# A change to a kernel

A Trainium2 kernel in Tile. Each change is traced through the code before it is run; then its result is given, and at the end why.

## The inputs

From the reference program:

~~~python
kernel_name = 'mk_hybrid_d1_jaxref_r8_484a71'
~~~

The reference program's inputs, by name, type and shape:

~~~text
L0_attn_a_x: float32 [4, 256, 512]
L0_attn_a_w_attn: float32 [1536, 512]
L0_attn_a_w_proj: float32 [512, 512]
L0_attn_a_adapter_wte: float32 [10, 512]
L0_attn_a_gating: float32 [1]
L0_attn_b_in_proj_w: float32 [18560, 512]
L0_attn_b_conv_w: float32 [10240, 1, 4]
L0_attn_b_conv_b: float32 [10240]
L0_attn_b_dt_bias: float32 [128]
L0_attn_b_A_log: float32 [128]
L0_attn_b_D: float32 [128]
L0_attn_b_norm_w: float32 [8192]
L0_attn_b_out_w: float32 [512, 8192]
L0_ffn_weight: float32 [512, 512]
L0_ffn_bias: float32 [512]
L0_ffn_centroids: float32 [64, 512]
L0_ffn_assignments: int32 [512]
~~~

## The kernel

This version passes the check below. Parts that the changes do not touch are left out, as marked.

~~~python
from contextlib import ExitStack
import numpy as np
import concourse.bass as bass
import concourse.tile as tile
# ... lines 5 to 10 stand in the diff
AX = mybir.AxisListType
PSUM = bass.MemoryType.PSUM
DRAM = bass.MemoryType.DRAM
P = 128
B, L, C = 4, 256, 512
NT = B * L
TT = NT // P
KC = C // P
NH, HD = 32, 16
NA = 10
H, PD, N, G = 128, 64, 128, 8
INTER = H * PD
NB = INTER // P
GB = NB // G
NCL = 64
EPS = 1e-5
COLS = {}
_at = 0
for _name, _w in (
    ("ident", 128), ("tri", 384), ("neg", 128), ("fold", 128), ("dup", 128),
    ("rq", 256), ("rk", 256), ("bdk", 4), ("bdv", 128), ("idx", 1),
):
    COLS[_name] = (_at, _at + _w)
    _at += _w
NCOL = _at
NCOL_KEEP = COLS["tri"][1]
def constants():
    c = np.zeros((P, NCOL), np.float32)
    def put(name, v):
# ... lines 40 to 47 stand in the diff
    put("dup", (slot & (r[:, None] % 32 == r[None, :] % 16)).astype(np.float32))
    theta = (
        np.float32(1.0)
        / np.float32(10000.0) ** (np.arange(0, HD, 2, dtype=np.float32) / np.float32(HD))
    ).astype(np.float32)
    angle = np.outer(np.arange(L, dtype=np.float32), theta).astype(np.float32)
    cos, sin = np.cos(angle).T, np.sin(angle).T
    table = np.tile(np.concatenate([cos, cos, -sin, sin], 0), (4, 1)).astype(np.float32)
    put("rq", table * np.float32(0.25))
    put("rk", table)
    put("bdk", (r[:, None] // 32 == np.arange(4)[None, :]).astype(np.float32))
    put("bdv", (np.arange(80)[:, None] // NA == r[None, :] // HD).astype(np.float32))
    put("idx", r[:, None].astype(np.float32))
    return c
@with_exitstack
def hybrid_kernel(
    ctx: ExitStack,
    tc: tile.TileContext,
    x_in, cst, wq, wk, wv, wte, wproj, gating,
    win, wdt, wout, nw, cw, cb, dskip, dtb, alog,
    ffw, ffb, cent, asg, out,
):
# ... lines 70 to 79 stand in the diff
        load(x[:, t, :], xv[:, t, :])
    load(con, cst[:, :NCOL_KEEP])
    ident = con[:, : COLS["ident"][1]]
# ... lines 83 to 97 stand in the diff
            ts = range(half * 4, half * 4 + 4)
            hs = slice(half * 4, half * 4 + 4)
            for t in ts:
                st = ln.tile([P, 6], F32, name="st")
                nc.vector.bn_stats(st, x[:, t, :])
                nc.vector.bn_aggr(mv[:, t, :], st)
            nc.scalar.activation(rstd[:, hs], mv[:, hs, 1], AF.Sqrt, bias=eps)
            nc.vector.reciprocal(rstd[:, hs], rstd[:, hs])
            for t in ts:
                xn = ln.tile([P, C], F32, name="xn")
                nc.vector.tensor_scalar(
                    xn, x[:, t, :], mv[:, t, 0:1], rstd[:, t : t + 1], ALU.subtract, ALU.mult
                )
# ... lines 111 to 117 stand in the diff
            w1 = pool("a_w", 1)
            wk_ = pool("a_qkv", 1)
            p2 = pool("a2", 2)
            p3 = pool("a3", 3)
            ps = pool("a_m", 2, space=PSUM)
            ps_s = pool("a_s", 3, space=PSUM)
            ps_t = pool("a_t", 2, space=PSUM)
            ps_y = pool("a_y", 1, space=PSUM)
            acon = w1.tile([P, NCOL - NCOL_KEEP], F32, name="acon")
            load(acon, cst[:, NCOL_KEEP:])
            col = lambda name: acon[:, COLS[name][0] - NCOL_KEEP : COLS[name][1] - NCOL_KEEP]
            wq_s = w1.tile([P, KC, 2 * C], F32, name="wq_s")
            wk_s = w1.tile([P, KC, 2 * C], F32, name="wk_s")
            wv_s = w1.tile([P, KC, C], F32, name="wv_s")
            wp_s = w1.tile([P, KC, C], F32, name="wp_s")
            wte_s = w1.tile([P, KC, 80], F32, name="wte_s")
            gate_s = w1.tile([P, 1], F32, name="gate_s")
            load(wte_s, wte)
            load(wk_s, wk)
            load(wv_s, wv)
# ... lines 138 to 151 stand in the diff
                    nc.tensor.matmul(
                        pk[:, blk, :], wk_s[:, k, blk * P : (blk + 1) * P], wte_s[:, k, :NA],
                        start=(k == 0), stop=(k == KC - 1),
                    )
            ak = w1.tile([P, 8, NA], F32, name="ak")
            nc.vector.tensor_copy(ak, pk)
            pk2 = ps.tile([P, 8, NA], F32, name="pk2", tag="m")
            nc.tensor.matmul(
                pk2.rearrange("p b a -> p (b a)"), col("dup"), ak.rearrange("p b a -> p (b a)"),
                start=True, stop=True,
            )
            akbd = w1.tile([P, 8, 4, NA], F32, name="akbd")
            nc.vector.tensor_copy(ak, pk2)
            nc.vector.tensor_tensor(
                akbd,
                ak.unsqueeze(2).to_broadcast([P, 8, 4, NA]),
                col("bdk").unsqueeze(1).unsqueeze(3).to_broadcast([P, 8, 4, NA]),
                ALU.mult,
            )
            pv = ps.tile([80, C], F32, name="pv", tag="m")
            for k in range(KC):
                nc.tensor.matmul(
                    pv, wte_s[:, k, :], wv_s[:, k, :], start=(k == 0), stop=(k == KC - 1)
                )
            avbd = w1.tile([80, 4, P], F32, name="avbd")
            nc.vector.tensor_tensor(
                avbd,
                pv.rearrange("p (s c) -> p s c", s=4),
# ... lines 180 to 186 stand in the diff
                toks = slice(hb * 512, hb * 512 + 512)
                qs = wk_.tile([P, 8, 512], F32, name="qs")
                kr = wk_.tile([P, 8, 512], F32, name="kr")
                v = wk_.tile([P, 4, C], F32, name="v")
                for blk in range(8):
                    pq = ps.tile([P, 512], F32, name="pq", tag="m")
                    for k in range(KC):
                        nc.tensor.matmul(
                            pq, wk_s[:, k, blk * P : (blk + 1) * P], xnT[:, k, toks],
                            start=(k == 0), stop=(k == KC - 1),
                        )
                    kc = p2.tile([P, 512], F32, name="kc")
                    nc.vector.tensor_tensor(
                        kc.rearrange("p (b t) -> p b t", b=2),
                        pq.rearrange("p (b t) -> p b t", b=2), rk, ALU.mult,
                    )
                    pq = ps.tile([P, 512], F32, name="pq", tag="m")
                    for k in range(KC):
                        nc.tensor.matmul(
                            pq, wq_s[:, k, blk * P : (blk + 1) * P], xnT[:, k, toks],
                            start=(k == 0), stop=(k == KC - 1),
                        )
                    nc.vector.tensor_tensor(
                        qs[:, blk, :].rearrange("p (b t) -> p b t", b=2),
                        pq.rearrange("p (b t) -> p b t", b=2), rq, ALU.mult,
                    )
                    pf = ps.tile([P, 512], F32, name="pf", tag="m")
                    nc.tensor.matmul(pf, col("fold"), kc, start=True, stop=True)
                    nc.scalar.copy(kr[:, blk, :], pf)
                for tt in range(4):
                    t = hb * 4 + tt
                    pq = ps.tile([P, 512], F32, name="pq", tag="m")
                    for k in range(KC):
                        nc.tensor.matmul(
                            pq, xnT[:, k, t * P : (t + 1) * P], wv_s[:, k, :],
                            start=(k == 0), stop=(k == KC - 1),
                        )
                    nc.scalar.copy(v[:, tt, :], pq)
                state = {}
                def begin(tt):
                    pa = ps.tile([P, NH, NA], F32, name="pa", tag="m")
# ... lines 228 to 234 left out
                    nm = p2.tile([P, NH], F32, name="nm")
                    nc.vector.tensor_reduce(nm, pa, AX.X, ALU.max, negate=True)
                    ea = p2.tile([P, NH, NA], F32, name="ea")
                    nc.vector.tensor_tensor(
                        ea, pa, nm.unsqueeze(2).to_broadcast([P, NH, NA]), ALU.add
                    )
                    nc.scalar.activation(ea, ea, AF.Exp, scale=float(4.0 / np.sqrt(np.float32(C))))
                    sa = p2.tile([P, NH], F32, name="sa")
                    nc.vector.tensor_reduce(sa, ea, AX.X, ALU.add)
                    nc.vector.reciprocal(sa, sa)
                    nc.vector.tensor_scalar(sa, sa, gate_s, None, ALU.mult)
                    nc.vector.tensor_tensor(
                        ea, ea, sa.unsqueeze(2).to_broadcast([P, NH, NA]), ALU.mult
                    )
                    pt = ps.tile([80, 4, P], F32, name="pt", tag="m")
# ... lines 250 to 255 left out
                    rs = p2.tile([P, NH], F32, name="rs")
                    state[tt] = {"paT": paT, "rs": rs}
                def scores(tt, heads):
                    b, it = divmod(tt, 2)
                    n = P * (it + 1)
                    nh = len(heads)
                    sc = ps_s.tile([P, nh, n], F32, name="sc", tag="sc")
                    for u, h in enumerate(heads):
                        blk, s = divmod(h, 4)
                        rows = slice(32 * s, 32 * s + 32)
                        nc.tensor.matmul(
                            sc[:, u, :],
                            qs[rows, blk, tt * P : (tt + 1) * P],
                            kr[rows, blk, b * L : b * L + n],
                            start=True, stop=True,
                        )
                    nc.vector.tensor_tensor(
                        sc[:, :, n - P :], sc[:, :, n - P :],
                        col("neg").unsqueeze(1).to_broadcast([P, nh, P]), ALU.add,
                    )
                    nm = p3.tile([P, nh], F32, name="nmx", tag="nmx")
                    nc.vector.tensor_reduce(nm, sc, AX.X, ALU.max, negate=True)
                    e = p3.tile([P, nh, n], F32, name="e", tag="e")
                    rs = state[tt]["rs"]
                    for u, h in enumerate(heads):
                        nc.scalar.activation(
                            e[:, u, :], sc[:, u, :], AF.Exp, bias=nm[:, u : u + 1],
                            accum_out=rs[:, h : h + 1],
                        )
                    return e
# ... lines 286 to 297 left out
                def weigh(tt, heads, eT, first):
                    b, it = divmod(tt, 2)
                    if first:
                        state[tt]["y"] = ps_y.tile([P, C], F32, name="py", tag="py")
                    py = state[tt]["y"]
                    for u, h in enumerate(heads):
                        for jt in range(it + 1):
                            nc.tensor.matmul(
                                py[:, h * HD : (h + 1) * HD],
# ... lines 307 to 310 left out
                def end(tt):
                    t = hb * 4 + tt
                    st = state.pop(tt)
                    ry = p2.tile([P, NH], F32, name="ry")
                    nc.vector.reciprocal(ry, st["rs"])
                    y = p2.tile([P, C], F32, name="y")
                    nc.vector.tensor_tensor(
                        y.rearrange("p (h d) -> p h d", h=NH),
                        st["y"].rearrange("p (h d) -> p h d", h=NH),
                        ry.unsqueeze(2).to_broadcast([P, NH, HD]), ALU.mult,
                    )
                    pa = ps.tile([P, C], F32, name="pya", tag="m")
# ... lines 323 to 327 left out
                    nc.vector.tensor_tensor(y, y, pa, ALU.add)
                    tr = ps.tile([P, KC, P], F32, name="tr", tag="m")
                    for k in range(KC):
                        nc.tensor.transpose(tr[:, k, :], y[:, k * P : (k + 1) * P], ident)
                    yT = p2.tile([P, KC, P], F32, name="yT")
                    nc.scalar.copy(yT, tr)
                    po = ps.tile([P, C], F32, name="po", tag="m")
                    for k in range(KC):
                        nc.tensor.matmul(
                            po, yT[:, k, :], wp_s[:, k, :], start=(k == 0), stop=(k == KC - 1)
                        )
                    nc.vector.tensor_tensor(x[:, t, :], x[:, t, :], po, ALU.add)
                todo = []
                for tt in range(4):
# ... lines 342 to 345 left out
                    for i, heads in enumerate(sets):
                        todo.append((tt, heads, i == 0, i == len(sets) - 1))
                es_, eTs = {}, {}
                for i in range(len(todo) + 3):
                    if i < len(todo):
                        tt, heads, first, last = todo[i]
                        if first:
                            begin(tt)
                        es_[i] = scores(tt, heads)
                    if 2 <= i < len(todo) + 2:
                        tt, heads, first, last = todo[i - 2]
                        eTs[i - 2] = turn(tt, heads, es_.pop(i - 2))
                    if i >= 3:
                        tt, heads, first, last = todo[i - 3]
                        weigh(tt, heads, eTs.pop(i - 3), first)
                        if last:
                            end(tt)
    def ffn(final):
        with ExitStack() as es:
            pool = lambda name, bufs, **kw: es.enter_context(tc.tile_pool(name=name, bufs=bufs, **kw))
            w1 = pool("f1", 1)
            p2 = pool("f2", 2)
# ... lines 368 to 374 stand in the diff
            cnt = ps_c.tile([NCL, P], F32, name="cnt", tag="cnt")
# ... lines 376 to 390 stand in the diff
                e = p2.tile([P, NCL], F32, name="fe")
                se = p2.tile([P, 1], F32, name="fse")
                nc.scalar.activation(e, pl, AF.Exp, bias=nm, scale=10.0, accum_out=se)
                nc.vector.reciprocal(se, se)
                nc.vector.tensor_scalar(hits[:, t, :], e, se, 0.01, ALU.mult, ALU.is_gt)
                nc.vector.tensor_reduce(qsel[:, t : t + 1], hits[:, t, :], AX.X, ALU.max)
                nc.vector.tensor_tensor(dense[:, t, :], pd, ffb_s, ALU.add)
            for t in range(TT):
                nc.tensor.matmul(
                    cnt, hits[:, t, :], ones, start=(t == 0), stop=(t == TT - 1)
                )
            csel = w1.tile([NCL, P], F32, name="csel")
            nc.vector.tensor_scalar(csel, cnt, 0.5, None, ALU.is_gt)
            pr = ps.tile([P, C], F32, name="pr", tag="m")
            nc.tensor.matmul(pr, csel, onehot, start=True, stop=True)
            rsel = w1.tile([P, C], F32, name="rsel")
            nc.vector.tensor_copy(rsel, pr)
            ov = out.rearrange("(t p) c -> p t c", p=P)
            for t in range(TT):
                nc.vector.scalar_tensor_tensor(
                    dense[:, t, :], dense[:, t, :], qsel[:, t : t + 1], rsel, ALU.mult, ALU.mult
                )
                if final:
                    nc.vector.tensor_tensor(dense[:, t, :], x[:, t, :], dense[:, t, :], ALU.add)
                    load(ov[:, t, :], dense[:, t, :])
                else:
                    nc.gpsimd.tensor_tensor(x[:, t, :], x[:, t, :], dense[:, t, :], ALU.add)
    def mixer():
# ... lines 419 to 446 stand in the diff
            cw_s = w1.tile([P, NB + 2 * G, 4], F32, name="cw_s")
            load(cw_s, cw)
            cb_s = w1.tile([P, NB + 2 * G], F32, name="cb_s")
            load(cb_s, cb)
            nw_s = w1.tile([P, NB], F32, name="nw_s")
# ... lines 452 to 471 stand in the diff
                nc.vector.scalar_tensor_tensor(e, v, -1.0, v, ALU.mult, ALU.min)
                nc.scalar.activation(e, e, AF.Exp)
                lg = dp.tile([P, NT], F32, name="dl")
                nc.scalar.activation(lg, e, AF.Ln, bias=ones[:, 0:1])
                s = dp.tile([P, NT], F32, name="dsr")
                nc.vector.tensor_scalar(s, e, 1.0 / 3.0, -0.5, ALU.mult, ALU.add)
                nc.vector.tensor_tensor(s, s, e, ALU.mult)
                nc.vector.scalar_tensor_tensor(s, s, 1.0, e, ALU.add, ALU.mult)
                nc.vector.tensor_tensor(s, s, lg, ALU.subtract)
                nc.vector.scalar_tensor_tensor(s, e, 0.01, s, ALU.is_lt, ALU.mult)
                nc.vector.tensor_tensor(lg, lg, s, ALU.add)
                dt = dp.tile([P, NT], F32, name="ddt")
                nc.vector.scalar_tensor_tensor(dt, v, 0.0, lg, ALU.max, ALU.add)
                nc.vector.tensor_scalar(dt, dt, 0.0, None, ALU.max)
                da = dp.tile([P, NT], F32, name="dda")
                nc.vector.tensor_scalar(da, dt, a_s, -1.0, ALU.mult, ALU.mult)
                nc.vector.memset(s, 1.0)
                nc.vector.memset(s.rearrange("p (c i) -> p c i", i=P)[:, :, 0:1], 0.0)
                cum = dp.tile([P, NT], F32, name="dcum")
                nc.vector.tensor_tensor_scan(cum, s, da, 0.0, ALU.mult, ALU.add)
                load(cumd, cum)
# ... lines 493 to 513 stand in the diff
                nc.scalar.activation(
                    acc, pp, AF.Identity, bias=cb_s[:, ch : ch + 1], scale=cw_s[:, ch, 3:4]
                )
                av = acc.rearrange("p (b t) -> p b t", b=B)
                pv = pp.rearrange("p (b t) -> p b t", b=B)
                for tap in range(3):
                    d = 3 - tap
                    nc.vector.scalar_tensor_tensor(
# ... lines 522 to 568 stand in the diff
                    hs = slice(half * 4, half * 4 + 4)
                    tr = ps.tile([P, 4, P], F32, name="trx", tag="m")
# ... lines 571 to 670 stand in the diff
    ffn(True)
def arrange(inputs):
    f = {k[3:]: np.asarray(v) for k, v in inputs.items()}
    def turned(w):
        return np.ascontiguousarray(w.T.reshape(-1, P, w.shape[0]).transpose(1, 0, 2))
    wa = f["attn_a_w_attn"]
    r = np.arange(2 * C)
    head, d = r // 32, r % 32
# ... lines 679 to 692 stand in the diff
        "cst": constants(),
        "wq": turned(wa[:C][slots]),
        "wk": turned(wa[C : 2 * C][slots]),
        "wv": turned(wa[2 * C :]),
        "wte": turned(wte),
        "wproj": turned(f["attn_a_w_proj"]),
        "gating": f["attn_a_gating"].reshape(1, 1),
        "win": win,
        "wdt": turned(wi[(2 * NB + 2 * G) * P :]),
        "wout": wo,
        "nw": f["attn_b_norm_w"].reshape(NB, P).T,
        "cw": cw,
        "cb": f["attn_b_conv_b"].reshape(-1, P).T,
        "dskip": np.repeat(f["attn_b_D"], PD).reshape(NB, P).T,
        "dtb": f["attn_b_dt_bias"].reshape(H, 1),
        "alog": f["attn_b_A_log"].reshape(H, 1),
        "ffw": turned(f["ffn_weight"]),
        "ffb": f["ffn_bias"].reshape(1, C),
        "cent": turned(f["ffn_centroids"]),
        "asg": f["ffn_assignments"].reshape(1, C),
    }
    return {k: np.ascontiguousarray(v) for k, v in a.items()}
def kernel(**inputs):
# ... lines 716 to 719 left out
    for name, a in arrange(inputs).items():
        arrays[f"in_{name}_dram"] = a
        args.append(
            nc.dram_tensor(
                f"in_{name}_dram", a.shape, mybir.dt.from_np(a.dtype), kind="ExternalInput"
            ).ap()
        )
    args.append(nc.dram_tensor("out_0_dram", (NT, C), F32, kind="ExternalOutput").ap())
# ... lines 728 to 730 left out
    return r.results[0]["out_0_dram"].reshape(B, L, C)
~~~

## The check

Each version is built for the chip and then run in the instruction-level simulator with its race detector on. The run must end, and the outputs must be finite and agree with the reference within bounds. A version can fail by a data race, a semaphore race, a deadlock, NaN or inf, wrong values, a read of memory that it has not written, or a refusal by the build. The simulator fills memory that was never written with NaN and refuses most reads of bytes that still belong to an earlier tile. Tile gives a tile its slot at its first write; tiles of one tag take their slots in the order in which the code first writes them, while other ready work may be reordered; a deadlock over slots is found when the kernel is built.

## Change 1, to the kernel above

~~~diff
--- before.py
+++ after.py
@@ -5,6 +5,7 @@
 from concourse import mybir
 from concourse._compat import with_exitstack
 F32 = mybir.dt.float32
+F32R = mybir.dt.float32r
 I32 = mybir.dt.int32
 AF = mybir.ActivationFunctionType
 ALU = mybir.AluOpType
@@ -40,8 +41,8 @@
         c[: v.shape[0], COLS[name][0] : COLS[name][1]] = v
     r = np.arange(P)
     put("ident", np.eye(P, dtype=np.float32))
-    upper = (r[None, :] >= r[:, None]).astype(np.float32) * 0.25
-    put("tri", np.concatenate([upper, np.full((P, P), 0.25, np.float32), upper], 1))
+    upper = (r[None, :] >= r[:, None]).astype(np.float32)
+    put("tri", np.concatenate([upper, upper, np.ones((P, P), np.float32)], 1))
     put("neg", np.where(r[None, :] > r[:, None], -1e30, 0.0).astype(np.float32))
     slot = r[:, None] // 32 == r[None, :] // 32
     put("fold", (slot & (r[:, None] % 16 == r[None, :] % 16)).astype(np.float32))
@@ -70,10 +71,8 @@
     nc = tc.nc
     load = nc.sync.dma_start
     keep = ctx.enter_context(tc.tile_pool(name="keep", bufs=1))
-    ln = ctx.enter_context(tc.tile_pool(name="ln", bufs=2))
     dram = ctx.enter_context(tc.tile_pool(name="dram", bufs=1, space=DRAM))
     x = keep.tile([P, TT, C], F32, name="x")
-    xnT = keep.tile([P, KC, NT], F32, name="xnT")
     con = keep.tile([P, NCOL_KEEP], F32, name="con")
     xv = x_in.rearrange("(t p) c -> p t c", p=P)
     for t in range(TT):
@@ -83,15 +82,21 @@
     tri = con[:, COLS["tri"][0] : COLS["tri"][1]]
     eps = keep.tile([P, 1], F32, name="eps")
     nc.vector.memset(eps, EPS)
-    eps4 = keep.tile([P, 1], F32, name="eps4")
-    nc.vector.memset(eps4, 4 * EPS)
     ones = keep.tile([P, P], F32, name="ones")
     nc.vector.memset(ones, 1.0)
-    ffw_s = keep.tile([P, KC, C], F32, name="ffw_s")
-    cent_s = keep.tile([P, KC, NCL], F32, name="cent_s")
-    ffb_s = keep.tile([P, C], F32, name="ffb_s")
-    onehot = keep.tile([NCL, C], F32, name="onehot")
-    def layernorm(ps):
+    def split(hl, v):
+        nc.scalar.copy(hl[0], v)
+        nc.vector.tensor_tensor(hl[1], v, hl[0].bitcast(F32), ALU.subtract)
+    def mm3(o, ls, rs):
+        n = len(ls)
+        for k in range(n):
+            (lh, ll), (rh, rl) = ls[k], rs[k]
+            nc.tensor.matmul(o, lh, rh, start=(k == 0), stop=False)
+            nc.tensor.matmul(o, lh, rl, start=False, stop=False)
+            nc.tensor.matmul(o, ll, rh, start=False, stop=(k == n - 1))
+    def layernorm(ps, xs):
+        es = ExitStack()
+        ln = es.enter_context(tc.tile_pool(name="ln", bufs=2))
         mv = ln.tile([P, TT, 2], F32, name="mv")
         rstd = ln.tile([P, TT], F32, name="rstd")
         for half in range(2):
@@ -111,7 +116,12 @@
                 tr = ps.tile([P, KC, P], F32, name="tr", tag="m")
                 for k in range(KC):
                     nc.tensor.transpose(tr[:, k, :], xn[:, k * P : (k + 1) * P], ident)
-                nc.scalar.copy(xnT[:, :, t * P : (t + 1) * P], tr)
+                ts_ = slice(t * P, (t + 1) * P)
+                if len(xs) == 1:
+                    nc.scalar.copy(xs[0][:, :, ts_], tr)
+                else:
+                    split([v[:, :, ts_] for v in xs], tr)
+        es.close()
     def attention():
         with ExitStack() as es:
             pool = lambda name, bufs, **kw: es.enter_context(tc.tile_pool(name=name, bufs=bufs, **kw))
@@ -138,14 +148,6 @@
             load(wq_s, wq)
             load(gate_s, gating.to_broadcast([P, 1]))
             load(wp_s, wproj)
-            load(cent_s, cent)
-            load(ffw_s, ffw)
-            load(ffb_s, ffb.to_broadcast([P, C]))
-            asg_i = w1.tile([NCL, C], I32, name="asg_i")
-            load(asg_i, asg.to_broadcast([NCL, C]))
-            asg_f = w1.tile([NCL, C], F32, name="asg_f")
-            nc.vector.tensor_copy(asg_f, asg_i)
-            nc.vector.tensor_scalar(onehot, asg_f, col("idx")[:NCL], None, ALU.is_equal)
             pk = ps.tile([P, 8, NA], F32, name="pk", tag="m")
             for blk in range(8):
                 for k in range(KC):
@@ -180,7 +182,8 @@
                 col("bdv")[:80].unsqueeze(1).to_broadcast([80, 4, P]),
                 ALU.mult,
             )
-            layernorm(ps)
+            xnT = w1.tile([P, KC, NT], F32, name="xnT")
+            layernorm(ps, [xnT])
             rq = col("rq").unsqueeze(1).to_broadcast([P, 2, L])
             rk = col("rk").unsqueeze(1).to_broadcast([P, 2, L])
             for hb in range(2):
@@ -368,7 +371,25 @@
             ps = pool("f_m", 3, space=PSUM)
             ps_l = pool("f_l", 2, space=PSUM)
             ps_c = pool("f_c", 1, space=PSUM)
-            layernorm(ps)
+            ffb_s = w1.tile([P, C], F32, name="ffb_s")
+            load(ffb_s, ffb.to_broadcast([P, C]))
+            idx_s = w1.tile([NCL, 1], F32, name="idx_s")
+            load(idx_s, cst[:NCL, COLS["idx"][0] : COLS["idx"][1]])
+            asg_i = w1.tile([NCL, C], I32, name="asg_i")
+            load(asg_i, asg.to_broadcast([NCL, C]))
+            onehot = w1.tile([NCL, C], F32, name="onehot")
+            nc.vector.tensor_copy(onehot, asg_i)
+            nc.vector.tensor_scalar(onehot, onehot, idx_s, None, ALU.is_equal)
+            xs = [w1.tile([P, KC, NT], F32R, name=f"fx{i}") for i in range(2)]
+            raw = w1.tile([P, KC, C], F32, name="ffw_r")
+            load(raw, ffw)
+            fw = [w1.tile([P, KC, C], F32R, name=f"ffw{i}") for i in range(2)]
+            split(fw, raw)
+            rawc = w1.tile([P, KC, NCL], F32, name="cent_r")
+            load(rawc, cent)
+            ce = [w1.tile([P, KC, NCL], F32R, name=f"cent{i}") for i in range(2)]
+            split(ce, rawc)
+            layernorm(ps, xs)
             hits = w1.tile([P, TT, NCL], F32, name="hits")
             qsel = w1.tile([P, TT], F32, name="qsel")
             dense = w1.tile([P, TT, C], F32, name="dense")
@@ -376,15 +397,11 @@
             for t in range(TT):
                 rows = slice(t * P, (t + 1) * P)
                 pl = ps_l.tile([P, NCL], F32, name="pl", tag="pl")
-                for k in range(KC):
-                    nc.tensor.matmul(
-                        pl, xnT[:, k, rows], cent_s[:, k, :], start=(k == 0), stop=(k == KC - 1)
-                    )
+                mm3(pl, [[v[:, k, rows] for v in xs] for k in range(KC)],
+                    [[v[:, k, :] for v in ce] for k in range(KC)])
                 pd = ps.tile([P, C], F32, name="pd", tag="m")
-                for k in range(KC):
-                    nc.tensor.matmul(
-                        pd, xnT[:, k, rows], ffw_s[:, k, :], start=(k == 0), stop=(k == KC - 1)
-                    )
+                mm3(pd, [[v[:, k, rows] for v in xs] for k in range(KC)],
+                    [[v[:, k, :] for v in fw] for k in range(KC)])
                 nm = p2.tile([P, 1], F32, name="fnm")
                 nc.vector.tensor_reduce(nm, pl, AX.X, ALU.max, negate=True)
                 nc.vector.tensor_scalar(nm, nm, 10.0, None, ALU.mult)
@@ -419,28 +436,29 @@
         with ExitStack() as es:
             pool = lambda name, bufs, **kw: es.enter_context(tc.tile_pool(name=name, bufs=bufs, **kw))
             w1 = pool("m1", 1)
-            pw = pool("mw", 4)
+            pw = pool("mw", 3)
             ps = pool("m_m", 2, space=PSUM)
             ps_p = pool("m_p", 2, space=PSUM)
             ps_y = pool("m_y", 1, space=PSUM)
-            NPIECE, PB = win.shape[0], win.shape[2]
-            pieces = {}
-            def weights(i):
-                for n in range(i // PB, min(i // PB + 4, NPIECE)):
-                    if n not in pieces:
-                        w = pw.tile([P, PB, KC, P], F32, name="w", tag="w")
-                        load(w, win[n])
-                        pieces[n] = w
-                return pieces[i // PB][:, i % PB]
+            NW = win.shape[0]
+            raws, pieces = {}, {}
+            xs = [w1.tile([P, KC, NT], F32R, name=f"mx{i}") for i in range(2)]
+            def fetch(i):
+                if i < NW and i not in raws:
+                    raws[i] = pw.tile([P, KC, P], F32, name="wr", tag="wr", bufs=3)
+                    load(raws[i], win[i])
+            def prepare(i):
+                for n in range(i, i + 3):
+                    fetch(n)
+                if i < NW and i not in pieces:
+                    pieces[i] = [pw.tile([P, KC, P], F32R, name=f"w{j}", tag=f"w{j}") for j in range(2)]
+                    split(pieces[i], raws.pop(i))
             def project(w):
                 pp = ps_p.tile([P, NT], F32, name="pp", tag="pp")
                 for half in range(2):
                     cols = slice(half * 512, half * 512 + 512)
-                    for k in range(KC):
-                        nc.tensor.matmul(
-                            pp[:, cols], w[:, k, :], xnT[:, k, cols],
-                            start=(k == 0), stop=(k == KC - 1),
-                        )
+                    mm3(pp[:, cols], [[v[:, k, :] for v in w] for k in range(KC)],
+                        [[v[:, k, cols] for v in xs] for k in range(KC)])
                 return pp
             wdt_s = w1.tile([P, KC, P], F32, name="wdt_s")
             load(wdt_s, wdt)
@@ -452,20 +470,19 @@
             load(nw_s, nw)
             dh = w1.tile([P, NB], F32, name="dh")
             load(dh, dskip)
-            nc.vector.tensor_scalar(dh, dh, 0.5, None, ALU.mult)
             dtb_s = w1.tile([P, 1], F32, name="dtb_s")
             load(dtb_s, dtb)
             a_s = w1.tile([P, 1], F32, name="a_s")
             load(a_s, alog)
             nc.scalar.activation(a_s, a_s, AF.Exp)
-            weights(0)
-            layernorm(ps)
+            layernorm(ps, xs)
             cumd = dram.tile([H, NT], F32, name="cumd")
-            cum_t = w1.tile([P, TT, H], F32, name="cum_t")
+            col_t = w1.tile([P, H, B, 3], F32, name="col_t")
             dt_t = w1.tile([P, TT, H], F32, name="dt_t")
-            suf_t = w1.tile([P, B, H], F32, name="suf_t")
             with tc.tile_pool(name="dt", bufs=1) as dp:
-                pp = project(wdt_s)
+                wd = [dp.tile([P, KC, P], F32R, name=f"wd{i}") for i in range(2)]
+                split(wd, wdt_s)
+                pp = project(wd)
                 v = dp.tile([P, NT], F32, name="dv")
                 nc.scalar.activation(v, pp, AF.Identity, bias=dtb_s)
                 e = dp.tile([P, NT], F32, name="de")
@@ -493,21 +510,25 @@
                 suf = dp.tile([P, B, P], F32, name="dsuf")
                 first = cum.rearrange("p (b c i) -> p b c i", b=B, c=2)[:, :, 0, :]
                 nc.vector.tensor_tensor(
-                    suf, first[:, :, P - 1 : P].to_broadcast([P, B, P]), first, ALU.subtract
+                    suf, first, first[:, :, P - 1 : P].to_broadcast([P, B, P]), ALU.subtract
                 )
                 for half in range(2):
-                    for src, dst, scale in ((cum, cum_t, 1.0), (dt, dt_t, 0.5)):
+                    for src, d in ((cum, 0), (dt, 1)):
                         tr = ps.tile([P, 4, P], F32, name="trd", tag="m")
                         for q in range(4):
                             c = half * 4 + q
                             nc.tensor.transpose(tr[:, q, :], src[:, c * P : (c + 1) * P], ident)
-                        nc.scalar.activation(
-                            dst[:, half * 4 : half * 4 + 4, :], tr, AF.Copy, scale=scale
-                        )
+                        if d:
+                            nc.scalar.copy(dt_t[:, half * 4 : half * 4 + 4, :], tr)
+                        else:
+                            nc.scalar.copy(
+                                col_t[:, :, 2 * half : 2 * half + 2, 0:2].rearrange("p h b c -> p b c h"),
+                                tr.rearrange("p (b c) h -> p b c h", b=2),
+                            )
                 tr = ps.tile([P, 4, P], F32, name="trd", tag="m")
                 for b in range(B):
                     nc.tensor.transpose(tr[:, b, :], suf[:, b, :], ident)
-                nc.scalar.copy(suf_t, tr)
+                nc.scalar.copy(col_t[:, :, :, 2].rearrange("p h b -> p b h"), tr)
             p2 = pool("m2", 2)
             def conv(pp, ch, tag, bufs):
                 acc = p2.tile([P, NT], F32, name="acc", tag=tag, bufs=bufs)
@@ -522,47 +543,38 @@
                         av[:, :, d:], pv[:, :, : L - d], cw_s[:, ch, tap : tap + 1], av[:, :, d:],
                         ALU.mult, ALU.add,
                     )
-                th = p2.tile([P, NT], F32, name="th", tag="th")
-                nc.scalar.activation(th, acc, AF.Tanh, scale=0.5)
-                nc.vector.scalar_tensor_tensor(acc, th, 1.0, acc, ALU.add, ALU.mult)
+                nc.scalar.activation(acc, acc, AF.Silu)
                 return acc
-            def group_scores(g):
-                bt = conv(project(weights(18 * g)), NB + g, "gb", GB + 1)
-                ct = conv(project(weights(18 * g + 1)), NB + G + g, "gb", GB + 1)
-                gm = p2.tile([P, B, 3 * P], F32, name="gm", tag="gm")
+            def scores(bt, ct):
+                gm = p2.tile([P, B, 3, P], F32, name="gm", tag="gm")
                 for b in range(B):
-                    pg = ps.tile([P, 3 * P], F32, name="pg", tag="m")
-                    nc.tensor.matmul(
-                        pg[:, : 2 * P], bt[:, b * L : b * L + P], ct[:, b * L : (b + 1) * L],
-                        start=True, stop=True,
-                    )
-                    nc.tensor.matmul(
-                        pg[:, 2 * P :], bt[:, b * L + P : (b + 1) * L], ct[:, b * L + P : (b + 1) * L],
-                        start=True, stop=True,
-                    )
-                    nc.vector.tensor_tensor(gm[:, b, :], pg, tri, ALU.mult)
+                    pg = ps.tile([P, 3, P], F32, name="pg", tag="m")
+                    k0, k1 = bt[:, b * L : b * L + P], bt[:, b * L + P : (b + 1) * L]
+                    q0, q1 = ct[:, b * L : b * L + P], ct[:, b * L + P : (b + 1) * L]
+                    nc.tensor.matmul(pg[:, 0, :], k0, q0, start=True, stop=True)
+                    nc.tensor.matmul(pg[:, 2, :], k0, q1, start=True, stop=True)
+                    nc.tensor.matmul(pg[:, 1, :], k1, q1, start=True, stop=True)
+                    nc.vector.tensor_tensor(gm[:, b], pg, tri.rearrange("p (s i) -> p s i", s=3), ALU.mult)
                 return gm
             def rows(h):
-                r = p2.tile([P, NT], F32, name="r", tag="r", bufs=3)
+                r = p2.tile([P, NT], F32, name="r", tag="r", bufs=2)
                 load(r, cumd[h : h + 1, :].to_broadcast([P, NT]))
                 return r
-            def decayed(h, r, gm):
+            def differences(h, r):
                 e = p2.tile([P, B, 3, P], F32, name="em", tag="em")
-                for b in range(B):
-                    r0, r1 = r[:, b * L : b * L + P], r[:, b * L + P : (b + 1) * L]
-                    nc.vector.tensor_scalar(
-                        e[:, b, 0, :], r0, cum_t[:, 2 * b, h : h + 1], 0.0, ALU.subtract, ALU.min
-                    )
-                    nc.vector.tensor_scalar(
-                        e[:, b, 1, :], r1, suf_t[:, b, h : h + 1], 0.0, ALU.add, ALU.min
-                    )
-                    nc.vector.tensor_scalar(
-                        e[:, b, 2, :], r1, cum_t[:, 2 * b + 1, h : h + 1], 0.0, ALU.subtract, ALU.min
-                    )
-                ef = e.rearrange("p b s i -> p (b s i)")
-                nc.scalar.activation(ef, ef, AF.Exp)
-                nc.vector.tensor_tensor(ef, ef, gm.rearrange("p b i -> p (b i)"), ALU.mult)
+                rv = r.rearrange("p (b c i) -> p b c i", b=B, c=2)
+                for o, i, cl in (
+                    (e[:, :, 0:2, :], rv, col_t[:, h, :, 0:2]),
+                    (e[:, :, 2:3, :], rv[:, :, 1:2, :], col_t[:, h, :, 2:3]),
+                ):
+                    n = cl.shape[-1]
+                    nc.vector.tensor_tensor(
+                        o, i, cl.unsqueeze(3).to_broadcast([P, B, n, P]), ALU.subtract
+                    )
+                nc.scalar.activation(e, e, AF.Exp)
                 return e
+            def weighted(e, gm):
+                nc.vector.scalar_tensor_tensor(e, e, 1.0, gm, ALU.min, ALU.mult)
             def turned(n, x2):
                 xd = p2.tile([P, TT, P], F32, name="xd", tag="xd", bufs=1)
                 for half in range(2):
@@ -571,100 +583,141 @@
                     for q in range(4):
                         c = half * 4 + q
                         nc.tensor.transpose(tr[:, q, :], x2[:, c * P : (c + 1) * P], ident)
-                    nc.vector.tensor_tensor(
-                        xd[:, hs, :].rearrange("p c (h d) -> p c h d", h=2),
-                        tr.rearrange("p c (h d) -> p c h d", h=2),
-                        dt_t[:, hs, 2 * n : 2 * n + 2].unsqueeze(3).to_broadcast([P, 4, 2, PD]),
-                        ALU.mult,
-                    )
+                    nc.scalar.copy(xd[:, hs, :], tr)
+                xv = xd.rearrange("p c (h d) -> p c h d", h=2)
+                nc.gpsimd.tensor_tensor(
+                    xv, xv, dt_t[:, :, 2 * n : 2 * n + 2].unsqueeze(3).to_broadcast([P, TT, 2, PD]),
+                    ALU.mult,
+                )
                 return xd
-            def mixed(n, x2, gt, xd, es2, sq):
+            def product(xd, es2):
                 py = ps_y.tile([P, B, L], F32, name="pyy", tag="pyy")
                 for b in range(B):
                     for hh in range(2):
                         o = py[hh * PD : (hh + 1) * PD, b, :]
                         d = slice(hh * PD, (hh + 1) * PD)
-                        ev = es2[hh][:, b].rearrange("p s i -> p (s i)")
-                        nc.tensor.matmul(o, xd[:, 2 * b, d], ev[:, : 2 * P], start=True, stop=False)
-                        nc.tensor.matmul(
-                            o[:, P:], xd[:, 2 * b + 1, d], ev[:, 2 * P :], start=False, stop=True
-                        )
-                gb = p2.tile([P, NT], F32, name="gb", tag="gb", bufs=GB + 1)
+                        ev = es2[hh]
+                        nc.tensor.matmul(o[:, :P], xd[:, 2 * b, d], ev[:, b, 0, :], start=True, stop=True)
+                        nc.tensor.matmul(o[:, P:], xd[:, 2 * b, d], ev[:, b, 2, :], start=True, stop=False)
+                        nc.tensor.matmul(o[:, P:], xd[:, 2 * b + 1, d], ev[:, b, 1, :], start=False, stop=True)
+                return py
+            def gated(n, x2, gt, py, sq):
+                gb = p2.tile([P, NT], F32, name="gb", tag="gb", bufs=3)
                 nc.vector.scalar_tensor_tensor(
                     gb, x2, dh[:, n : n + 1], py.rearrange("p b t -> p (b t)"), ALU.mult, ALU.add
                 )
                 nc.vector.tensor_tensor(gb, gb, gt, ALU.mult)
+                load(spill[(n // GB) % 2][n % GB], gb)
                 if sq is None:
                     sq = p2.tile([P, NT], F32, name="sq", tag="sq")
                     nc.scalar.activation(sq, gb, AF.Square)
                 else:
-                    s1 = p2.tile([P, NT], F32, name="s1", tag="th")
+                    s1 = p2.tile([P, NT], F32, name="s1", tag="s1", bufs=1)
                     nc.scalar.activation(s1, gb, AF.Square)
                     nc.gpsimd.tensor_tensor(sq, sq, s1, ALU.add)
-                return gb, sq
-            def out_weights(g):
-                ws = []
-                for half in range(2):
-                    w = p2.tile([P, 4, C], F32, name="wo", tag="wo")
-                    load(w, wout[2 * g + half])
-                    n0 = g * GB + half * 4
-                    nc.gpsimd.tensor_tensor(
-                        w, w, nw_s[:, n0 : n0 + 4].unsqueeze(2).to_broadcast([P, 4, C]), ALU.mult
-                    )
-                    ws.append(w)
-                return ws
-            def finish(gbs, sq, ws):
+                return sq
+            spill = [dram.tile([GB, P, NT], F32, name=f"spill{i}") for i in range(2)]
+            def out_weights(g, k):
+                r = pw.tile([P, C], F32, name="wor", tag="wor", bufs=2)
+                load(r, wout[g * GB + k])
+                n = g * GB + k
+                w = [pw.tile([P, C], F32R, name=f"wo{j}", tag=f"wo{j}", bufs=GB) for j in range(2)]
+                nc.scalar.activation(w[0], r, AF.Copy, scale=nw_s[:, n : n + 1])
+                nc.vector.scalar_tensor_tensor(
+                    w[1], r, nw_s[:, n : n + 1], w[0].bitcast(F32), ALU.mult, ALU.subtract
+                )
+                return w
+            def root(sq):
                 pq = ps.tile([P, TT], F32, name="pqs", tag="m")
                 for t in range(TT):
                     nc.tensor.matmul(
                         pq[:, t : t + 1], sq[:, t * P : (t + 1) * P], ones[:, 0:1], start=True, stop=True
                     )
                 rg = p2.tile([P, TT], F32, name="rg", tag="rg")
-                nc.scalar.activation(rg, pq, AF.Sqrt, bias=eps4, scale=1.0 / (GB * P))
+                nc.scalar.activation(rg, pq, AF.Sqrt, bias=eps, scale=1.0 / (GB * P))
                 nc.vector.reciprocal(rg, rg)
-                for t in range(TT):
-                    po = ps.tile([P, C], F32, name="pog", tag="m")
-                    for k in range(GB):
-                        nc.tensor.matmul(
-                            po, gbs[k][:, t * P : (t + 1) * P], ws[k // 4][:, k % 4, :],
-                            start=(k == 0), stop=(k == GB - 1),
-                        )
-                    nc.vector.scalar_tensor_tensor(
-                        x[:, t, :], po, rg[:, t : t + 1], x[:, t, :], ALU.mult, ALU.add
-                    )
-            gms, stage, gbs, sqs, wos = {}, {}, {}, {}, {}
-            gms[0] = group_scores(0)
+                return rg
+            def recall(g, t):
+                hl = []
+                for half in range(2):
+                    r = p2.tile([P, 4, P], F32, name="gr", tag="gr", bufs=2)
+                    load(r, spill[g % 2][half * 4 : half * 4 + 4, :, t * P : (t + 1) * P].rearrange("k p t -> p k t"))
+                    s = [p2.tile([P, 4, P], F32R, name=f"gh{j}", tag=f"gh{j}", bufs=3) for j in range(2)]
+                    split(s, r)
+                    hl.append(s)
+                return hl
+            def finish(t, hl, ws, rg):
+                po = ps.tile([P, C], F32, name="pog", tag="m")
+                mm3(po, [[v[:, k % 4, :] for v in hl[k // 4]] for k in range(GB)],
+                    [[v for v in ws[k]] for k in range(GB)])
+                nc.vector.scalar_tensor_tensor(
+                    x[:, t, :], po, rg[:, t : t + 1], x[:, t, :], ALU.mult, ALU.add
+                )
+            order = [("b", 0), ("c", 0)]
+            for n in range(NB):
+                order += [("x", n), ("g", n)]
+                if n % GB == 6 and n // GB + 1 < G:
+                    order.append(("b", n // GB + 1))
+                if n % GB == 7 and n // GB + 1 < G:
+                    order.append(("c", n // GB + 1))
+            at = {v: i for i, v in enumerate(order)}
+            def projected(kind, n):
+                i = at[kind, n]
+                prepare(i + 1)
+                prepare(i + 2)
+                return project(pieces.pop(i))
+            prepare(0)
+            prepare(1)
+            bt = conv(projected("b", 0), NB, "gb", 3)
+            ct = conv(projected("c", 0), NB + G, "gb", 3)
+            gms = {0: scores(bt, ct)}
             rr = {h: rows(h) for h in range(2)}
-            for n in range(NB + 2):
-                g = n // GB
-                if n < NB:
-                    gi = n % GB
-                    if gi == 6:
-                        wos[g] = out_weights(g)
-                    i = 18 * g + 2 + 2 * gi
-                    x2 = conv(project(weights(i)), n, "x2", 2)
-                    pp = project(weights(i + 1))
-                    gt = p2.tile([P, NT], F32, name="gt", tag="gt")
-                    nc.scalar.activation(gt, pp, AF.Tanh, scale=0.5)
-                    nc.vector.scalar_tensor_tensor(gt, gt, 1.0, pp, ALU.add, ALU.mult)
-                if 1 <= n <= NB:
-                    m = n - 1
+            stage, sqs, wos, rgs, todo = {}, {}, {}, {}, []
+            recalled = []
+            PER = {1: 2, 2: 2, 3: 2, 4: 1, 5: 1}
+            for i in range(NB + 8):
+                g, gi = divmod(i, GB)
+                if i < NB:
+                    x2 = conv(projected("x", i), i, "x2", 2)
+                if 1 <= i <= NB:
+                    m = i - 1
+                    px2, gt, xd, em = stage.pop(m)
+                    py = product(xd, em)
                     sq = sqs.get(m // GB)
-                    gb, sqs[m // GB] = mixed(m, *stage.pop(m), sq)
-                    gbs.setdefault(m // GB, []).append(gb)
-                if n < NB:
-                    if gi == GB - 1 and g + 1 < G:
-                        gms[g + 1] = group_scores(g + 1)
-                    xd = turned(n, x2)
+                    sqs[m // GB] = gated(m, px2, gt, py, sq)
+                if i < NB:
+                    pp = projected("g", i)
+                    gt = p2.tile([P, NT], F32, name="gt", tag="gt", bufs=1)
+                    nc.scalar.activation(gt, pp, AF.Silu)
                     em = []
-                    for h in (2 * n, 2 * n + 1):
-                        em.append(decayed(h, rr.pop(h), gms[g]))
+                    for h in (2 * i, 2 * i + 1):
+                        em.append(differences(h, rr.pop(h)))
                         if h + 2 < H:
                             rr[h + 2] = rows(h + 2)
-                    stage[n] = (x2, gt, xd, em)
-                if n >= GB + 1 and (n - 1) % GB == 0:
-                    q = (n - 1) // GB - 1
-                    finish(gbs.pop(q), sqs.pop(q), wos.pop(q))
+                if gi == 0 and i >= GB:
+                    rgs[g - 1] = root(sqs.pop(g - 1))
+                    todo = [(g - 1, t) for t in range(TT)]
+                for _ in range(PER.get(gi, 0)):
+                    if recalled:
+                        q, t, hl = recalled.pop(0)
+                        finish(t, hl, wos[q], rgs[q])
+                if i < NB:
+                    xd = turned(i, x2)
+                    if gi == 6 and g + 1 < G:
+                        bt = conv(projected("b", g + 1), NB + g + 1, "gb", 3)
+                    if gi == 7 and g + 1 < G:
+                        ct = conv(projected("c", g + 1), NB + G + g + 1, "gb", 3)
+                        gms[g + 1] = scores(bt, ct)
+                    for e in em:
+                        weighted(e, gms[g])
+                    stage[i] = (x2, gt, xd, em)
+                for _ in range(PER.get(gi + 1, 0)):
+                    if todo:
+                        q, t = todo.pop(0)
+                        recalled.append((q, t, recall(q, t)))
+                if gi >= 5 and g < G:
+                    ks = {5: (0, 1, 2), 6: (3, 4, 5), 7: (6, 7)}[gi]
+                    wos.setdefault(g, []).extend(out_weights(g, k) for k in ks)
     attention()
     ffn(False)
     mixer()
@@ -679,14 +732,17 @@
     slots = head * HD + np.where(d < HD, d, (d - HD + HD // 2) % HD)
     wte = np.tile(f["attn_a_adapter_wte"], (8, 1))
     wi = f["attn_b_in_proj_w"]
-    order = []
-    for g in range(G):
-        order += [2 * NB + g, 2 * NB + G + g]
-        for n in range(g * GB, (g + 1) * GB):
-            order += [NB + n, n]
+    order = [2 * NB, 2 * NB + G]
+    for n in range(NB):
+        order += [NB + n, n]
+        g, gi = divmod(n, GB)
+        if g + 1 < G and gi == 6:
+            order.append(2 * NB + g + 1)
+        if g + 1 < G and gi == 7:
+            order.append(2 * NB + G + g + 1)
     blocks = wi[: (2 * NB + 2 * G) * P].reshape(-1, P, KC, P)[order]
-    win = np.ascontiguousarray(blocks.reshape(-1, 2, P, KC, P).transpose(0, 4, 1, 3, 2))
-    wo = f["attn_b_out_w"].T.reshape(NB // 4, 4, P, C).transpose(0, 2, 1, 3)
+    win = np.ascontiguousarray(blocks.transpose(0, 3, 2, 1))
+    wo = f["attn_b_out_w"].T.reshape(NB, P, C)
     cw = f["attn_b_conv_w"].reshape(-1, P, 4).transpose(1, 0, 2)
     a = {
         "x": f["attn_a_x"].reshape(NT, C),
~~~

### Trace

1. Inventory, in diff order.
- An F32R dtype is added. Host `tri` becomes [upper, upper, ones] without 0.25.
- The global `ln`, `xnT`, `eps4`, `ffw_s`, `cent_s`, `ffb_s` and `onehot` go. `split`, `mm3` and a `layernorm` with its own pool arrive.
- Attention gets a local `xnT`.
- The FFN loads its own constants and uses F32R pairs.
- Mixer: new tags wr, w0/w1, wor, wo0/wo1, gr, gh0/gh1 and s1; `col_t` replaces `cum_t`/`suf_t`; Silu replaces Tanh; slots 1 and 2 of `e`/`gm` swap; two DRAM `spill` tiles are added; the loop runs NB+8 trips.
- Host: `win` is one block per entry, and `wo` is [NB, P, C].

2. `split` and `mm3`. `nc.scalar.copy(hl[0], v)` writes an F32R high part. The vector op then writes v minus that part into an F32R tile. Every F32R matmul operand that `split` fills is thus produced as F32R. In `layernorm`, v is PSUM `tr`: the DVE op has one PSUM input and one SBUF input, and it waits for ACT because it reads hl[0], so the two reads of the bank are ordered. In `mm3` only k=0's first product has start=True and the last has stop=True. Each of pl, pd, po and the halves of pp has its own bank for its group. The dropped low×low term is negligible.

3. FFN. `onehot` is written by `tensor_copy` from `asg_i`, then compared with `idx_s`, loaded from column "idx" of cst. Could the threshold flip a token? The maximum softmax over 64 clusters is at least 1/64, above 0.01, so `qsel` is 1 whatever the rounding; `csel` is an OR over 1024 tokens. Its space (xs 32768, raw 8192, fw 16384, dense 16384 and small tiles) is near 88 KB.

4. Attention space drops by the removed weights. Its `xnT` is written by `layernorm(ps, [xnT])` before any projection that reads it.

5. Weight ring. prepare(0) fetches 0, 1, 2 and splits 0. prepare(1) fetches 3 and splits 1. In projected("b",0), prepare(1) runs `fetch(1)`: 1 was popped from `raws`, so a second load of block 1 is issued into a tile nobody reads. Does that hold a slot? Its only accessor is its own load, so it is released when that lands. prepare(2) then fetches 4 and splits 2; unsplit tiles are 3 and 4. In steady state each projection issues one such dead load, and at most three live tiles need slots. prepare(n) is never called after pieces.pop(n), so no stale tile reaches `split`. Tags w0/w1 have 3 slots; block i+2 takes that of i-1, already projected. At the end `i < NW` (144) stops both paths. Wasteful, but sound.

6. Order. The device sequence is b0, c0, then x n, g n, with b after gi=6 and c after gi=7. Host: 2NB, 2NB+G, NB+n, n, then the same insertions. transpose(0,3,2,1) gives [block, in, KC, out], matching `wr`.

7. Decay matrix. `col_t[...,0:2]` gets cum by (b, chunk): half 1 fills b=2,3. `col_t[...,2]` is cum_j minus the chunk-0 last value, so slot 2 is r1 + last - cum_j. `gm` slot 2 is k0·q1 times ones; slots 0 and 1 are diagonal blocks times upper. `product` pairs xd[2b] with slots 0 and 2, and xd[2b+1] with slot 1. Correct.

8. Overflow: the former `ALU.min` with 0 before Exp is gone. For masked i<j, cum_i - cum_j is positive over up to 127 steps and may pass 88, giving inf in `e`. `weighted` computes min(e, 1) then times gm, so inf becomes 1 and then 0. No NaN arises and no output sees inf. What remains is whether an intermediate inf is itself refused; the stated demand is on outputs. This stays a risk, since the input values are not printed.

9. Scale factors. Tanh forms gave twice silu, compensated by 0.25, 0.5 and 4·EPS. With true Silu, `tri`, `dt_t`, `dh` and `eps` are all unscaled. Consistent.

10. PSUM in `product`: each start clears bits in its bank and quadrants, but the accumulating `start=False` into o[:, P:] directly follows its own start, and finished regions keep their data. In `pg` nothing accumulates. Banks: m 2, pp 4, pyy 2, total 8.

11. Slots in the mixer. em has 2 slots: product(i-1) precedes differences(i). xd and gt with one slot: readers come before the next writer. gb at i=7 holds bt, the gated tile and ct: 3. wo has 8 slots: the eighth finish of a group is at gi=5, before `out_weights` of k=0.

12. gh tags have 3 slots, but a trip with two recalls makes 4 tiles per tag. Does the fourth deadlock? It waits for finish(t0) in the next trip. That finish reads tiles 0 and 1, `wos` and a po slot; no earlier m tile, projection or product depends on tile 3. Other ready work may pass the held split, so no cycle closes.

13. Spill. All eight blocks of group g are written by i=8(g+1), before the first recall there. Recalls end at gi=4 while group g+1 writes the other buffer. DRAM tiles are tracked, as `cumd` is. Trips 64 to 71 issue root(7), 8 recalls and 8 finishes.

14. Mixer bytes. keep: 16384+2048+32+512=18976. w1: 32768+2048+1280+320+256+256+64+6144+4096=47232. pw: 6144+12288+4096+32768=55296. m2: gb, gm, em, gh 4×12288; r, x2, sq 3×8192; xd, s1, gt, gr 4×4096; rg 64: 90176. Total 211680 against about 212,800. It fits by about 1,200 bytes. The dt pool (about 34 KB) closes before m2 opens.

15. Operands. gpsimd touches only SBUF. Access patterns have at most three free dimensions. Activation Copy with a [P,1] scale is an ordinary pointer scale. Silu is among the functions the Trainium skill lists for ScalarE.

16. Weighing: no printed line yields a certain fault. The riskiest new accesses are the Exp before its clamp, closed by `scalar_tensor_tensor(e, e, 1.0, gm, ALU.min, ALU.mult)`, and the space margin of about 1,200 bytes. The forecast is a pass, with inf on the way as the chief alternative.

Verdict before the run: it passes the check (chance of passing: 72 in 100).

### Result

The version produced NaN or inf.

~~~text
NonfiniteError: dt.float32@em_3932_set:[[1536, 128], [1, 1536]]_acted has 10085 nonfinite elements, 5.129496256510416%
~~~

## Trying a fix

Step 8 found it: `em_3932` is the tile `e` in `differences`, 128 rows of 1536, where `nc.scalar.activation(e, e, AF.Exp)` left 10085 of 196608 elements non-finite. The check refuses them there, before `weighted` clamps, so the arguments need a ceiling of 0 before Exp.

~~~diff
--- before.py
+++ after.py
@@ -572,4 +572,5 @@
                         o, i, cl.unsqueeze(3).to_broadcast([P, B, n, P]), ALU.subtract
                     )
+                nc.vector.tensor_scalar(e, e, 0.0, None, ALU.min)
                 nc.scalar.activation(e, e, AF.Exp)
                 return e
~~~

With `ALU.min` against 0.0 ahead of Exp, every result lies between 0 and 1. Causal differences are at most 0 apart from rounding, and `gm` zeroes the masked ones, so the intended values stay. The operation works in place on `e`: no tile, slot or byte is added. The main risk is a later fault hidden so far, in the spill and recall path, the split weights or the output error. Chance of passing: 85 in 100.

The patched version passed the check.

The run confirms that a ceiling of 0 before Exp closes the fault, and that no second fault shows under this check; the patched version was not run on a chip. It adds a Vector pass over all of `e` and gives up the change's single, late clamp. By the code's arithmetic the late clamp already repaired the values, so the patch likely only quiets the check. Slot 2 needs none, and `ALU.min` with 1.0 in `weighted` is now redundant: `tensor_tensor` with `ALU.mult` would do there.

## Why change 1 failed

The rule comes from the check's text ("NaN or inf") and the message: a nonfinite result of an `activation` fails even if no output sees it.

Before the change, `ALU.min` with 0.0 in the `tensor_scalar` lines of `decayed` held every exponent at 0 or below ahead of Exp. In the diagonal slots only masked entries needed it.

On a chip, by the code's arithmetic, min(inf, 1) = 1, and `tri` makes it 0, so likely only the checker objects. That was not run. Any value above 1 that Exp gives for a finite overflow, inf or not, meets the same min and the same zero; only a NaN might not.

The trace in hindsight. Step 8 reached the exact mechanism, then set it aside with "the stated demand is on outputs". The check does ask that the outputs be finite, but that this is its only demand was assumed: its list of failures says "NaN or inf" without limiting it to outputs. Step 16 repeated the error by calling the Exp closed by a line that runs after Exp has already written inf.

Step 8 also excused itself by the unprinted input values. They are indeed not printed, but the removed clamps sat before Exp in the passing code, and up to 127 decay steps in each of 128 heads made an overflow likely.

The weight ring, the slot and bank counts and the 211680-byte sum of the other steps recount correctly. The margin of about 1,200 bytes and the four `gh` tiles per tag in a two-recall trip remain in the patched version, which passed.

To carry over. When a change moves a clamp from before an Exp to after it, bound the exponent over masked entries too: a later min and zero mask repair the values but not the inf that Exp writes, which this check refuses.
